# A change to a kernel

A Trainium2 kernel in raw Bass for eight cores. Each change is traced through the code before it is run; then its result is given, and at the end why.

## The inputs

From the reference program:

~~~python
kernel_name = 'mk_macaron_d1_jaxref_r8_aea259'
_drawn_inputs = setup_inputs
def setup_inputs(seed: int=0):
    np.random.seed(seed)
    _w = jnp.asarray
    def _L0_attn_setup():
        import jax, jax.numpy as jnp
        import numpy as np
        NUM_HEADS = 16
        key = jax.random.key(seed)
        ks = jax.random.split(key, 11)
        B, S, D = (4, 128, 128)
        M = 128
        hd = D // NUM_HEADS
        s = 0.02
        return {'x': jax.random.normal(ks[0], (B, S, D), jnp.float32), 'Wq': jax.random.normal(ks[1], (D, D), jnp.float32) * s, 'bq': jax.random.normal(ks[2], (D,), jnp.float32) * s, 'Wk': jax.random.normal(ks[3], (D, D), jnp.float32) * s, 'bk': jax.random.normal(ks[4], (D,), jnp.float32) * s, 'Wv': jax.random.normal(ks[5], (D, D), jnp.float32) * s, 'bv': jax.random.normal(ks[6], (D,), jnp.float32) * s, 'Wo': jax.random.normal(ks[7], (D, D), jnp.float32) * s, 'bo': jax.random.normal(ks[8], (D,), jnp.float32) * s, 'rel_k': jax.random.normal(ks[9], (2 * M + 1, hd), jnp.float32), 'rel_v': jax.random.normal(ks[10], (2 * M + 1, hd), jnp.float32)}
    _L0_attn_in = _L0_attn_setup()
    def _L0_ffn_setup():
        import jax, jax.numpy as jnp
        import numpy as np
        HIDDEN = 128
        INTER = 512
        key = jax.random.key(seed)
        k1, k2, k3, k4, k5 = jax.random.split(key, 5)
        hidden_states = jax.random.normal(k1, (4, 256, HIDDEN), dtype=jnp.float32)
        W1 = jax.random.normal(k2, (HIDDEN, INTER), dtype=jnp.float32) * (1.0 / np.sqrt(HIDDEN))
        b1 = jax.random.normal(k3, (INTER,), dtype=jnp.float32) * 0.02
        W2 = jax.random.normal(k4, (INTER, HIDDEN), dtype=jnp.float32) * (1.0 / np.sqrt(INTER))
        b2 = jax.random.normal(k5, (HIDDEN,), dtype=jnp.float32) * 0.02
        return {'hidden_states': hidden_states, 'W1': W1, 'b1': b1, 'W2': W2, 'b2': b2}
    _L0_ffn_in = _L0_ffn_setup()
    _d = {'L0_attn_x': _L0_attn_in['x'], 'L0_attn_Wq': _L0_attn_in['Wq'], 'L0_attn_bq': _L0_attn_in['bq'], 'L0_attn_Wk': _L0_attn_in['Wk'], 'L0_attn_bk': _L0_attn_in['bk'], 'L0_attn_Wv': _L0_attn_in['Wv'], 'L0_attn_bv': _L0_attn_in['bv'], 'L0_attn_Wo': _L0_attn_in['Wo'], 'L0_attn_bo': _L0_attn_in['bo'], 'L0_attn_rel_k': _L0_attn_in['rel_k'], 'L0_attn_rel_v': _L0_attn_in['rel_v'], 'L0_ffn_W1': _L0_ffn_in['W1'], 'L0_ffn_b1': _L0_ffn_in['b1'], 'L0_ffn_W2': _L0_ffn_in['W2'], 'L0_ffn_b2': _L0_ffn_in['b2']}
    _x0 = _d['L0_attn_x']
    _d['L0_attn_x'] = jax.random.normal(jax.random.fold_in(jax.random.key(seed), 1), (8, 512, 128), dtype=_x0.dtype)
    del _x0
    return _d
def setup_inputs(seed=0):
    import zlib
    import numpy as np
    out = dict(_drawn_inputs(seed))
    spreads = {}
    factors = {'L0_attn_Wq': 6.465,
     'L0_attn_bq': 8.0,
     'L0_attn_Wk': 8.0,
     'L0_attn_bk': 8.0,
     'L0_attn_Wv': 7.096,
     'L0_attn_bv': 8.0,
     'L0_attn_bo': 3.181,
     'L0_attn_rel_k': 5.117,
     'L0_ffn_b1': 5.104,
     'L0_ffn_b2': 3.433}
    for name, (base, spread) in spreads.items():
        noise = np.random.default_rng([zlib.crc32(name.encode()), seed]).standard_normal(out[name].shape)
        drawn = base * np.exp(spread * noise) if base else spread * noise
        out[name] = jnp.asarray(drawn.astype(out[name].dtype))
    for name, factor in factors.items():
        out[name] = (out[name] * factor).astype(out[name].dtype)
    return out
~~~

## The kernel

This version passes the check below. Parts that the changes do not touch are left out, as marked.

~~~python
from contextlib import ExitStack
import numpy as np
import concourse.bass as bass
from concourse import mybir
F32 = mybir.dt.float32
BF16 = mybir.dt.bfloat16
ALU = mybir.AluOpType
ACT = mybir.ActivationFunctionType
AX = mybir.AxisListType.X
CORES = 8
P = 128
S, D = 512, 128
H, HD = 16, 8
INTER = 512
REL = 128
NC = S // P
UQ = 32
UPG = P // UQ
UNITS = S // UQ
COLS = H * UQ
HALF_S = S // 2
EPS = 1e-5
SCALE = float(HD) ** -0.5
PAIRS = [(0, 0), (0, 1), (0, 2), (1, 0), (1, 1), (1, 2), (2, 0), (2, 1)]
PARTS = 3
NP = len(PAIRS)
Q_ROWS = [slice(0, 3), slice(3, 6), slice(6, 8)]
HALF = NP * HD
TR0, TRW = 512, 1024
NEARW = 2 * REL + 1
TV0 = 2 * P - 1
TVW = 3 * P
QUAD = 4
TILES = P // (QUAD * HD)
# ... lines 35 to 41 stand in the diff
def small_constants():
    p = np.arange(P)
    ident = np.eye(P, dtype=np.float32)
    part = np.zeros((P, PARTS), np.float32)
    part[p, [PAIRS[r % NP][1] for r in p]] = 1
    own = np.zeros((P, 2, QUAD), np.float32)
    own[p, p // 32 % 2, QUAD - 1 - (p % 32) // HD] = 1
    spread = np.zeros((P, 2, P), np.float32)
    gather = np.zeros((P, 2, P), np.float32)
    for h in range(H):
        quad, place, region = seat(h)
        for d in range(HD):
            spread[32 * quad + SUM_ROW + place, region, HD * h + d] = 1
            gather[32 * quad + HD * place + d, region, HD * h + d] = 1
    sel = np.zeros((P, 2, 3, 32), np.float32)
    for place in range(3):
        sel[p, p // HALF, place, HD * place + p % HD] = 1
    return np.ascontiguousarray(np.concatenate(
        [ident, part, own.reshape(P, -1), spread.reshape(P, -1), gather.reshape(P, -1), sel.reshape(P, -1)], axis=1))
def stack_constants():
    p, r = np.arange(P)[:, None], np.arange(P)[None, :]
    head, hp, pair = p % 32 // HD, r // HALF, np.array(PAIRS)[r % NP]
    same_d = p % HD == (r % HALF) // NP
    mats = [same_d & (head == 2 * al + hp) & (pair[:, :, 1] == i) for al in range(2) for i in range(PARTS)]
# ... lines 66 to 68 left out
CW = small_constants().shape[1]
# ... lines 70 to 73 left out
def build(nc, x, wqT, wkT, wvT, woT, bq, bk, bv, bo, relk_rows, relv, w1, b1, w2, b2, cst, stk, out):
    with ExitStack() as ctx:
        def sb(name, shape, dt=F32):
            return ctx.enter_context(nc.sbuf_tensor(name, shape, dt))
        def ps(name, shape):
            return ctx.enter_context(nc.psum_tensor(name, shape, F32))
        def sem(name):
            return ctx.enter_context(nc.semaphore(name))
        stack_q = nc.dram_tensor("stack_q", (3, H, HD, NP, S), BF16).ap()
        relv_ext = nc.dram_tensor("relv_ext", (2 * TV0 + 1, HD), F32).ap()
        w1_sb = sb("w1_sb", [P, INTER])
        w2_sb = sb("w2_sb", [P, NC, D])
# ... lines 86 to 94 stand in the diff
        own = cst_sb[:, C_OWN:C_SPREAD].rearrange("p (a b) -> p a b", a=2)
# ... lines 96 to 102 stand in the diff
        tv = sb("tv", [P, TVW * HD])
        x1 = sb("x1", [P, NC, D])
        xn3 = sb("xn3", [P, D])
        st4, mv4, rstd4 = sb("st4", [P, NC, 6]), sb("mv4", [P, NC, 2]), sb("rstd4", [P, NC])
        var4, var, minus_half = sb("var4", [P, NC]), sb("var", [P, 1]), sb("minus_half", [P, NC])
        st, mv, rstd = sb("st", [P, 6]), sb("mv", [P, 2]), sb("rstd", [P, 1])
        xn3T = sb("xn3T", [P, P])
        h3T = [sb(f"h3T{i}", [P, NC, P]) for i in range(2)]
        x2 = [sb(f"x2_{i}", [P, D]) for i in range(NC)]
        out_sb = [sb(f"out_sb{i}", [P, D]) for i in range(NC)]
        k2 = sb("k2", [P, H // 2, S], BF16)
        qh = sb("qh", [P, 2, H, P], BF16)
        qq = sb("qq", [P, 2, H, P], BF16)
        v_pad = sb("v_pad", [P, NC, H, 32])
        v_far = sb("v_far", [P, NC, H, 32])
        w = [sb(f"weights{i}", [P, NC, H, P]) for i in range(W_BUFS)]
        mtmp = sb("mtmp", [P, 2, H, UQ])
        mx = [sb(f"mx{i}", [P, COLS]) for i in range(2)]
        top = [sb(f"top{i}", [P, UPG]) for i in range(2)]
        mb = [sb(f"mb{i}", [P, COLS]) for i in range(2)]
        rown = sb("rown", [P, H, HALF])
        o_sb = sb("o_sb", [P, 2, P])
        rden, attT = sb("rden", [P, P]), sb("attT", [P, P])
        xn4 = [w[0][:, 0, NC * i:NC * i + NC, :] for i in range(2)]
        xnT = [w[0][:, 1, 0:NC, :].rearrange("p m t -> p (m t)"), xn2T[:]]
# ... lines 128 to 135 left out
        stk_f, qp, qe, qo, q_rest = room(2, [SEL_N * P // 2] + 3 * [PARTS * S // 2] + [S])
        stk_bf = stk_f.bitcast(BF16).rearrange("p (n r) -> p n r", n=SEL_N)
        kp, qp, qe, qo = (t.bitcast(BF16).rearrange("p (i s) -> p i s", i=PARTS) for t in (kp, qp, qe, qo))
        ps_s = ps("ps_s", [P, NC * COLS])
        ps_x = ps("ps_x", [P, 4 * 512])
        ps_m = ps_x[:, 0:512]
        ps_r = ps_x[:, 512:1024]
        def ps_o(G):
            return ps_x[:, 1024:1536] if G < NC - 1 else ps_s[:, 3 * COLS:4 * COLS]
        def post(G, i):
            if G == NC - 1:
                bank = (ps_s[:, 2 * COLS:3 * COLS], ps_s[:, 0:COLS], ps_s[:, COLS:2 * COLS], ps_m)[i]
                return bank[:, 0:P]
            return ps_x[:, 1536 + P * i:1536 + P * (i + 1)]
        x_loaded, cst_loaded, up_loaded, down_loaded = sem("x_loaded"), sem("cst_loaded"), sem("up_loaded"), sem("down_loaded")
        qkv_loaded, stk_loaded, relk_loaded = sem("qkv_loaded"), sem("stk_loaded"), sem("relk_loaded")
        ext_made, late_loaded, tv_loaded = sem("ext_made"), sem("late_loaded"), sem("tv_loaded")
        zeros_set, halves_set, zeroed, qeo_zeroed = sem("zeros_set"), sem("halves_set"), sem("zeroed"), sem("qeo_zeroed")
        ones_set, seats_set = sem("ones_set"), sem("seats_set")
        stats, var_made, rstds, xn_made = sem("stats"), sem("var_made"), sem("rstds"), sem("xn_made")
        transposed, xnT_made = sem("transposed"), sem("xnT_made")
        up_done, relu_done, down_done = sem("up_done"), sem("relu_done"), sem("down_done")
        half_made, xb_made, x1_made, x1_biased = sem("half_made"), sem("xb_made"), sem("x1_made"), sem("x1_biased")
        q_done, k_done, later_q_done, v_done = sem("q_done"), sem("k_done"), sem("later_q_done"), sem("v_done")
# ... lines 160 to 166 stand in the diff
        q_stored = sem("q_stored")
        q_ready = [sem(f"q_ready{g}") for g in range(NC)]
        scored, evacuated = sem("scored"), sem("evacuated")
        mtmp_made, maxed, max_known = sem("mtmp_made"), sem("maxed"), sem("max_known")
        max_turned, top_made, max_copied = sem("max_turned"), sem("top_made"), sem("max_copied")
        shifted, exped = sem("shifted"), sem("exped")
        rel_done = sem("rel_done")
        masked, w_read, o_done, o_copied = sem("masked"), sem("w_read"), sem("o_done"), sem("o_copied")
        compacted, rden_made, att_made = sem("compacted"), sem("rden_made"), sem("att_made")
        projected, x2_transposed = sem("projected"), sem("x2_transposed")
        x2_up_done, x2_down_done = sem("x2_up_done"), sem("x2_down_done")
        x2_made, x2_stats, x2_rstd, xn3_made = sem("x2_made"), sem("x2_stats"), sem("x2_rstd"), sem("xn3_made")
        x2_var, x2_biased = sem("x2_var"), sem("x2_biased")
        xn3T_made, h3_made, h3_last, fin_made = sem("xn3T_made"), sem("h3_made"), sem("h3_last"), sem("fin_made")
        out_stored = sem("out_stored")
        x_t = x.rearrange("(t p) d -> p t d", p=P)
        out_t = out.rearrange("(t p) d -> t p d", p=P)
        cst_loads = [(cst_sb[:, 0:C_SPREAD], cst[:, 0:C_SPREAD])]
        up_loads = [(w1_sb[:], w1), (b1_sb[:], b1)]
        relk_loads = [(relk_f, relk_rows)]
# ... lines 187 to 220 stand in the diff
                rows = slice(HALF * hp, HALF * hp + HALF)
                sp.dma_start(qh[rows, g % 2].rearrange("r (a hp) q -> r hp a q", hp=2)[:, hp],
                             stack_q[0].rearrange("(a hp) d c s -> hp (d c) a s", hp=2)[hp][:, :, q]
                             ).then_inc(q_ready[g], 16)
                sp.dma_start(qq[rows, g % 2], stack_q[1 + hp].rearrange("h d c s -> (d c) h s")[:, :, q]
                             ).then_inc(q_ready[g], 16)
        block = ctx.enter_context(nc.Block())
        @block.sync
        def _(sp):
            sp.dma_start(x_in, x_t).then_inc(x_loaded, 16)
            for loads, loaded in ((cst_loads, cst_loaded), (up_loads, up_loaded), (relk_loads, relk_loaded), (down_loads, down_loaded),
# ... lines 232 to 240 stand in the diff
            sp.dma_start(relv_ext[mid + NEARW:, :],
                         bass.AP(relv.tensor, 2 * REL * HD, [[0, mid], [1, HD]])).then_inc(ext_made, 16)
            sp.wait_ge(ext_made, 48)
            sp.dma_start(tv[:], bass.AP(relv_ext.tensor, 0, [[HD, P], [1, TVW * HD]])).then_inc(tv_loaded, 16)
            for n, cols in enumerate(LATER):
                for i, pairs in enumerate(Q_ROWS):
                    sp.wait_ge(even_odd[n], 2 * (i + 1))
                    for k, src in enumerate((qp, qe, qo)):
                        sp.dma_start(stack_q[k].rearrange("h d c s -> (h d) c s")[:, pairs, cols],
                                     src[:, i:i + 1, cols].to_broadcast([P, len(range(NP)[pairs]), cols.stop - cols.start])
                                     ).then_inc(q_stored, 16)
                if n == 0:
                    sp.wait_ge(q_stored, N_STORED)
                    load_queries(sp, 1)
            sp.wait_ge(q_stored, 2 * N_STORED)
            for g in range(2, NC):
                sp.wait_ge(scored, NC * UPG * (g - 1))
                load_queries(sp, g)
            for G in range(NC):
                sp.wait_ge(fin_made, G + 1)
                sp.dma_start(out_t[G], out_sb[G][:]).then_inc(out_stored, 16)
            sp.wait_ge(out_stored, 16 * NC)
        @block.tensor
        def _(pe):
            def transpose_half(i, hf):
                for m in (2 * hf, 2 * hf + 1):
                    pe.wait_ge(xn_made, NC * i + m + 1)
                    bank = ps_s[:, HALF_S * hf:HALF_S * hf + HALF_S] if i else ps_x[:, 512 * hf:512 * hf + HALF_S]
                    mm = pe.transpose(bank[:, P * (m % 2):P * (m % 2) + P], xn4[i][:, m, :], ident)
                mm.then_inc(transposed, 1)
            def warm(n, bank):
                for _ in range(n):
                    pe.matmul(bank, zeros[:, 0:P], zeros[:], start=True, stop=True)
            def stack_queries(i):
                pe.wait_ge(q_part[i], 1)
                for beta in range(4):
                    for b in range(4):
                        mm = pe.matmul(ps_x[:, 512 * b + P * beta:512 * b + P * beta + P],
                                       stk_bf[32 * b:32 * b + 32, SEL_R + PARTS * beta + i, :], qp[32 * b:32 * b + 32, i, 0:P],
                                       start=(i == 0 and beta == 0), stop=(i == PARTS - 1 and beta == 3), skip_group_check=True)
                if i == PARTS - 1:
                    mm.then_inc(q_stacked, 1)
            def stack_keys(hf):
                for i in range(PARTS):
                    pe.wait_ge(k_part[i], hf + 1)
                    for al in range(2):
                        for b in range(4):
                            mm = pe.matmul((ps_s, ps_x)[hf][:, 512 * b + HALF_S * al:512 * b + HALF_S * (al + 1)],
                                           stk_bf[32 * b:32 * b + 32, SEL_K + PARTS * al + i, :],
                                           kp[32 * b:32 * b + 32, i, HALF_S * hf:HALF_S * (hf + 1)],
                                           start=(i == 0 and al == 0), stop=(i == PARTS - 1 and al == 1), skip_group_check=True)
# ... lines 292 to 309 stand in the diff
                if j == 0 and g > 0 and 0 in chunks:
                    pe.wait_ge(q_ready[g], 64)
                for c in chunks:
                    if c % 2 == 0:
                        at_least(pe, evacuated, 2 * t + c // 2 - 1)
                    bank = ps_s[:, COLS * c:COLS * c + COLS]
                    for a in range(H // 2):
                        pe.matmul(bank[:, 2 * UQ * a:2 * UQ * (a + 1)], k2[:, a, P * c:P * c + P],
                                  qh[:, g % 2, 2 * a:2 * a + 2, UQ * j:UQ * j + UQ],
                                  start=(a == 0), stop=False, skip_group_check=True)
                    if abs(c - g) <= 1:
                        cols = bank.rearrange("p (h q) -> p h q", h=H)
                        for q in range(0, UQ, 2):
                            j0 = P * (c - g) - UQ * j - q + TR0
                            mm = pe.matmul(cols[:, :, q:q + 2], tr[:, j0:j0 + P],
                                           qq[:, g % 2, :, UQ * j + q:UQ * j + q + 2],
                                           start=False, stop=(q == UQ - 2), skip_group_check=True)
                    else:
                        j0 = TRW - P if c > g else 0
                        mm = pe.matmul(bank, tr[:, j0:j0 + P], qq[:, g % 2, :, UQ * j:UQ * j + UQ],
                                       start=False, stop=True, skip_group_check=True)
                    mm.then_inc(scored, 1)
            def turn(u):
                pe.wait_ge(maxed, u + 1)
                at_least(pe, max_copied, u)
                for b in range(UPG):
                    mm = pe.transpose(ps_m[:, P * b:P * b + P], mx[u % 2][:, P * b:P * b + P], ident)
                mm.then_inc(max_turned, 1)
            def spread_max(u):
                pe.wait_ge(top_made, u + 1)
                for b in range(UPG):
                    mm = pe.transpose(ps_m[:, P * b:P * b + P], top[u % 2][:, b:b + 1].to_broadcast([P, P]), ident)
                mm.then_inc(max_known, 1)
            def values(G, chunks):
                first, last = CHUNK_HALVES[G][0][0], CHUNK_HALVES[G][1][-1]
                pe.wait_ge(exped, UPG * (G + 1) + (1 if G == NC - 1 and last in chunks else 0))
                if first in chunks:
# ... lines 347 to 350 left out
                    if G == 0:
                        for laid in v_laid:
                            pe.wait_ge(laid, 4)
                for c in chunks:
                    v = v_far if abs(c - G) > 1 else v_pad
                    for n, h in enumerate(BY_QUADRANT):
                        quad, _, region = seat(h)
                        mm = pe.matmul(ps_o(G)[32 * quad:32 * quad + 32, P * region:P * region + P], v[:, c, h, :],
                                       w[G % W_BUFS][:, c, h, :], start=(c == first and n < 4), stop=False,
                                       skip_group_check=True)
                if last in chunks:
                    mm.then_inc(w_read, 1)
            def relative(u):
                G, j = divmod(u, UPG)
# ... lines 365 to 370 stand in the diff
                    at_least(pe, masked, 2 * G)
                near = [c for c in range(NC) if abs(c - G) <= 1]
                for op in range(UQ // ROWQ * j, UQ // ROWQ * (j + 1)):
                    for c in near:
                        for jj in range(TILES):
                            q0 = ROWQ * op + QUAD * jj
                            i0 = P * (c - G) - q0 + TV0 - (QUAD - 1)
                            mm = pe.matmul(ps_r[32 * jj:32 * jj + 32, H * QUAD * op:H * QUAD * (op + 1)],
                                           tv[:, HD * i0:HD * (i0 + QUAD)], w[G % W_BUFS][:, c, :, q0:q0 + QUAD],
                                           start=(c == near[0]), stop=(c == near[-1]))
                mm.then_inc(rel_done, 1)
            def select(G):
                pe.wait_ge(masked, 2 * (G + 1))
                for n in range(0, H, 4):
                    for pair in range(2):
                        for h in BY_QUADRANT[n:n + 4]:
                            quad, place, region = seat(h)
                            cols = ps_o(G)[32 * quad:32 * quad + 32, P * region:P * region + P]
                            mm = pe.matmul(cols.rearrange("p (o a r) -> p o a r", a=2, r=2 * QUAD)[:, :, pair],
                                           sel[:, pair, place, :], rown[:, h].rearrange("p (o r) -> p o r", r=2 * QUAD),
                                           start=False, stop=(region == 1 and pair == 1), skip_group_check=True)
                mm.then_inc(o_done, 1)
            def compact(G):
# ... lines 394 to 396 left out
                for n, rows in enumerate((spread, gather)):
                    for region in range(2):
                        mm = pe.matmul(post(G, n), rows[:, region, :], o_sb[:, region, :],
                                       start=(region == 0), stop=(region == 1))
                    mm.then_inc(compacted, 1)
            def project(G):
                pe.wait_ge(att_made, G + 1)
                pe.matmul(post(G, 0), attT[:], wo_sb[:], start=True, stop=True).then_inc(projected, 1)
# ... lines 405 to 407 left out
            def up(G):
                pe.wait_ge(xn3T_made, G + 1)
                for i in range(NC):
                    mm = pe.matmul(post(G, i), w1_sb[:, P * i:P * i + P], xn3T[:], start=True, stop=True)
                    if i == NC - 1 or G == NC - 1:
                        mm.then_inc(x2_up_done, 1)
            def down(G):
                if G < NC - 1:
                    pe.wait_ge(h3_made, G + 1)
                for i in range(NC):
                    if G == NC - 1:
                        pe.wait_ge((h3_made, h3_last)[i % 2], (G + 1, 1)[i % 2] + i // 2)
                    mm = pe.matmul(post(G, 0), h3T[G % 2][:, i, :], w2_sb[:, i, :], start=(i == 0), stop=(i == NC - 1))
                mm.then_inc(x2_down_done, 1)
# ... lines 422 to 426 left out
            for hf in range(2):
                pe.wait_ge(xnT_made, hf + 1)
                for i in range(NC):
                    mm = pe.matmul(ps_s[:, HALF_S * (NC * hf + i):HALF_S * (NC * hf + i + 1)], w1_sb[:, P * i:P * i + P],
                                   xnT[0][:, HALF_S * hf:HALF_S * (hf + 1)], start=True, stop=True)
                    if i % 2 == 1:
                        mm.then_inc(up_done, 1)
            pe.wait_ge(down_loaded, 16 * len(down_loads))
            for hf in range(2):
                pe.wait_ge(relu_done, hf + 1)
                for m in (2 * hf, 2 * hf + 1):
                    for i in range(NC):
                        mm = pe.matmul(ps_x[:, 512 * (2 + hf) + P * (m % 2):512 * (2 + hf) + P * (m % 2) + P],
                                       hT[:, i, P * m:P * m + P], w2_sb[:, i, :], start=(i == 0), stop=(i == NC - 1))
                mm.then_inc(down_done, 1)
            pe.wait_ge(qkv_loaded, 16 * len(qkv_loads))
            for hf in range(2):
                warm(WARM_NORM[hf], ps_x[:, S * hf:S * hf + S])
                transpose_half(1, hf)
                pe.wait_ge(xnT_made, 2 + hf + 1)
                if hf == 0:
                    pe.matmul(ps_s[:, S:S + HALF_S], wq_sb[:], xnT[1][:, 0:HALF_S], start=True, stop=True).then_inc(q_done, 1)
                pe.matmul(ps_s[:, S * (2 + hf):S * (2 + hf) + HALF_S], wk_sb[:],
                          xnT[1][:, HALF_S * hf:HALF_S * (hf + 1)], start=True, stop=True).then_inc(k_done, 1)
# ... lines 451 to 453 left out
                stack_queries(i)
            pe.wait_ge(q_left, 1)
            pe.wait_ge(k_left, 2)
            warm(WARM_SPLIT, ps_s[:, 0:S])
# ... lines 458 to 470 stand in the diff
            project_later_queries()
            project_values()
            scores(1, (0, 1))
# ... lines 474 to 584 left out
        def _(act):
            def copy_half(i, hf):
                act.wait_ge(transposed, 2 * i + hf + 1)
                bank = ps_s[:, HALF_S * hf:HALF_S * hf + HALF_S] if i else ps_x[:, 512 * hf:512 * hf + HALF_S]
                act.copy(xnT[i][:, HALF_S * hf:HALF_S * (hf + 1)], bank).then_inc(xnT_made, 1)
            def evacuate(t, pair):
# ... lines 591 to 596 left out
                dst = w[g % W_BUFS][:, 2 * pair:2 * pair + 2, :, UQ * j:UQ * j + UQ].rearrange("p c h q -> p (c h) q")
                src = ps_s[:, 2 * COLS * pair:2 * COLS * (pair + 1)].rearrange("p (a q) -> p a q", q=UQ)
                act.copy(dst, src).then_inc(evacuated, 1)
# ... lines 600 to 605 left out
            def copy_max(u):
                act.wait_ge(max_known, u + 1)
                at_least(act, shifted, u - 1)
                act.copy(mb[u % 2][:], ps_m).then_inc(max_copied, 1)
            def copy_o(G):
                act.wait_ge(o_done, G + 1)
                at_least(act, compacted, 2 * G)
                act.copy(o_sb[:].rearrange("p r q -> p (r q)"), ps_o(G)[:, 0:2 * P]).then_inc(o_copied, 1)
            def copy_x2(G):
                act.wait_ge(x2_transposed, G + 1)
                act.copy(xn3T[:], post(G, 0)).then_inc(xn3T_made, 1)
# ... lines 617 to 628 left out
            for hf in range(2):
                for i in range(NC):
                    act.wait_ge(up_done, 2 * hf + i // 2 + 1)
                    ins = act.activation(hT[:, i, HALF_S * hf:HALF_S * (hf + 1)],
                                         ps_s[:, HALF_S * (NC * hf + i):HALF_S * (NC * hf + i + 1)], ACT.Relu,
                                         bias=b1_sb[:, i:i + 1])
                ins.then_inc(relu_done, 1)
            act.wait_ge(tr_step, 8)
            for n in range(2):
                rows, a, z = slice(HALF * n, HALF * n + HALF), TR0 - REL + n, TR0 + REL + n
                act.copy(tr[rows, 0:a], tr[rows, a:a + 1].to_broadcast([HALF, a])).then_inc(tr_step, 1)
                act.copy(tr[rows, z + 1:TRW], tr[rows, z:z + 1].to_broadcast([HALF, TRW - z - 1])).then_inc(tr_step, 1)
            def upper_queries():
                act.wait_ge(q_done, 1)
                act.activation(qp[:, 0, 0:HALF_S], ps_s[:, S:S + HALF_S], ACT.Identity, bias=bq_sb[:, 0:1]).then_inc(q_part[0], 1)
            def middle_queries():
                act.wait_ge(q_left, 1)
                act.copy(qp[:, 1, 0:HALF_S], q_rest[:, 0:HALF_S]).then_inc(q_part[1], 1)
            def upper_keys(hf):
                act.wait_ge(k_done, hf + 1)
                act.activation(kp[:, 0, HALF_S * hf:HALF_S * (hf + 1)], ps_s[:, S * (2 + hf):S * (2 + hf) + HALF_S],
                               ACT.Identity, bias=bk_sb[:, 0:1]).then_inc(k_part[0], 1)
            def middle_keys(hf):
# ... lines 652 to 669 stand in the diff
            act.wait_ge(qkv_loaded, 16 * len(qkv_loads))
            copy_half(1, 0)
            upper_queries()
            upper_keys(0)
            copy_half(1, 1)
            middle_queries()
# ... lines 676 to 685 stand in the diff
            later_queries()
# ... lines 687 to 694 stand in the diff
            evacuate(3, 0)
            evacuate(3, 1)
            copy_max(1)
            evacuate(4, 0)
# ... lines 699 to 765 left out
        def _(dve):
            def moments(i, src, chunks):
                lo, hi = chunks[0], chunks[-1] + 1
                n0 = 2 * NC * i + 2 * lo
                for m in chunks:
                    dve.bn_stats(st4[:, m, :], src[:, m, :]).then_inc(stats, 1)
# ... lines 772 to 775 left out
                dve.tensor_scalar(var4[:, lo:hi], mv4[:, lo:hi, 1], EPS, None, ALU.add).then_inc(var_made, 1)
            def normalise(i, src, chunks):
                dve.wait_ge(rstds, 1 if i == 0 else 2 + chunks[0] // 2)
                for m in chunks:
                    dve.tensor_scalar(xn4[i][:, m, :], src[:, m, :], mv4[:, m, 0:1], rstd4[:, m:m + 1],
                                      ALU.subtract, ALU.mult).then_inc(xn_made, 1)
            def first_residual(hf):
                dve.wait_ge(down_done, hf + 1)
                dve.wait_ge(xb_made, 1)
                dve.scalar_tensor_tensor(out=x1[:, 2 * hf:2 * hf + 2, :],
                                         in0=ps_x[:, 512 * (2 + hf):512 * (2 + hf) + HALF_S].rearrange("p (m d) -> p m d", m=2),
                                         scalar=0.5, in1=xb[:, 2 * hf:2 * hf + 2, :],
                                         op0=ALU.mult, op1=ALU.add).then_inc(x1_made, 1)
            def left_queries():
                dve.wait_ge(q_part[0], 1)
                dve.scalar_tensor_tensor(out=q_rest[:, 0:HALF_S], in0=ps_s[:, S:S + HALF_S], scalar=bq_sb[:, 0:1],
                                         in1=qp[:, 0, 0:HALF_S], op0=ALU.add, op1=ALU.subtract).then_inc(q_left, 1)
            def left_keys(hf):
                cols = slice(HALF_S * hf, HALF_S * (hf + 1))
                dve.wait_ge(k_part[0], hf + 1)
                dve.scalar_tensor_tensor(out=k_rest[:, cols], in0=ps_s[:, S * (2 + hf):S * (2 + hf) + HALF_S],
                                         scalar=bk_sb[:, 0:1], in1=kp[:, 0, cols],
                                         op0=ALU.add, op1=ALU.subtract).then_inc(k_left, 1)
            def lower_queries():
                dve.wait_ge(q_part[1], 1)
                dve.tensor_tensor(qp[:, 2, 0:P], q_rest[:, 0:P], qp[:, 1, 0:P], ALU.subtract).then_inc(q_part[2], 1)
            def lower_keys(hf):
# ... lines 803 to 815 stand in the diff
                for parity in parities:
                    own_cols = rown[:].rearrange("p h (o j q) -> p h o j q", j=2, q=QUAD)[:, :, :, parity]
                    keep = own[:, parity, :].unsqueeze(1).unsqueeze(1).to_broadcast([P, H, P // ROWQ, QUAD])
                    dve.tensor_tensor(own_cols, ps_r.rearrange("p (o h q) -> p h o q", h=H, q=QUAD), keep,
# ... lines 820 to 857 left out
            def second_residual(G):
                dve.wait_ge(projected, G + 1)
                dve.wait_ge(x1_biased, 1)
                dve.tensor_tensor(x2[G][:], post(G, 0), x1[:, G, :], ALU.add).then_inc(x2_made, 1)
            def second_moments(G):
# ... lines 863 to 867 left out
                dve.tensor_scalar(var[:], mv[:, 1:2], EPS, None, ALU.add).then_inc(x2_var, 1)
# ... lines 869 to 873 left out
            def finish(G):
                dve.wait_ge(x2_down_done, G + 1)
                dve.wait_ge(x2_biased, G + 1)
                dve.scalar_tensor_tensor(out=out_sb[G][:], in0=post(G, 0), scalar=0.5, in1=x2[G][:],
                                         op0=ALU.mult, op1=ALU.add).then_inc(fin_made, 1)
            dve.memset(zeros[:], 0.0).then_inc(zeros_set, 1)
            dve.memset(qh[:, 0].rearrange("p h q -> p (h q)").bitcast(F32), 0.0).then_inc(zeroed, 1)
            dve.memset(qq[:, 0].rearrange("p h q -> p (h q)").bitcast(F32), 0.0).then_inc(zeroed, 1)
# ... lines 882 to 886 left out
            dve.tensor_copy(relk_part, relk_f).then_inc(tr_step, 1)
            dve.wait_ge(tr_step, 1)
            dve.tensor_tensor(relk_rest, relk_f, relk_part, ALU.subtract).then_inc(tr_step, 1)
            dve.tensor_scalar(relk_mix, relk_part, part[:, 0:1], None, ALU.mult).then_inc(tr_step, 1)
            dve.wait_ge(tr_step, 3)
            dve.tensor_copy(relk_part, relk_rest).then_inc(tr_step, 1)
            dve.wait_ge(tr_step, 4)
            dve.tensor_tensor(relk_rest, relk_rest, relk_part, ALU.subtract).then_inc(tr_step, 1)
            dve.scalar_tensor_tensor(out=relk_mix, in0=relk_part, scalar=part[:, 1:2], in1=relk_mix,
                                     op0=ALU.mult, op1=ALU.add).then_inc(tr_step, 1)
            dve.wait_ge(tr_step, 6)
            for n in range(2):
                rows, j0 = slice(HALF * n, HALF * n + HALF), TR0 - REL + n
                dve.scalar_tensor_tensor(out=tr[rows, j0:j0 + NEARW], in0=relk_rest[rows], scalar=part[rows, 2:3],
                                         in1=relk_mix[rows], op0=ALU.mult, op1=ALU.add).then_inc(tr_step, 1)
            first_residual(0)
            dve.wait_ge(x1_made, 1)
            moments(1, x1, range(0, 2))
            first_residual(1)
            normalise(1, x1, range(0, 2))
            dve.wait_ge(x1_made, 2)
            moments(1, x1, range(2, 4))
            normalise(1, x1, range(2, 4))
            dve.wait_ge(qkv_loaded, 16 * len(qkv_loads))
            left_queries()
            left_keys(0)
# ... lines 913 to 922 stand in the diff
                    dve.wait_ge(x2_up_done, NC + i)
                    dve.tensor_scalar(h3T[(NC - 1) % 2][:, i, :], post(NC - 1, i), b1_sb[:, i:i + 1], 0.0, ALU.add,
                                      ALU.max).then_inc(h3_last, 1)
# ... lines 926 to 934 stand in the diff
            top_of(1)
            unit_max(2)
            shift(0, (slice(0, NC),))
            pair_max(3)
            unit_max(3)
            top_of(2)
            shift(1, (slice(0, NC),))
# ... lines 942 to 944 left out
            shift(2, (slice(0, NC),))
# ... lines 946 to 949 left out
            shift(3, (slice(0, NC),))
            top_of(5)
            unit_max(6)
            shift(4, (slice(0, NC),))
            pair_max(7)
            shift(5, (slice(0, NC),))
# ... lines 956 to 1023 left out
        def _(pool):
            def root(norm, lo, hi):
                pool.wait_ge(var_made, norm)
                pool.tensor_tensor(rstd4[:, lo:hi], var4[:, lo:hi], minus_half[:, lo:hi], ALU.pow).then_inc(rstds, 1)
            def later_block(n):
                cols = LATER[n]
                for i in range(PARTS):
                    pool.wait_ge(q_part[i] if i < 2 else q_low, n + 1)
                    for k, dst in enumerate((qe, qo)):
                        pool.tensor_copy(dst[:, i, cols].rearrange("p (s two) -> p s two", two=2)[:, :, k],
                                         qp[:, i, cols].rearrange("p (s two) -> p s two", two=2)[:, :, k]
                                         ).then_inc(even_odd[n], 1)
                    if i == 1:
                        pool.tensor_tensor(qp[:, 2, cols], q_rest[:, cols], qp[:, 1, cols], ALU.subtract).then_inc(q_low, 1)
# ... lines 1038 to 1044 stand in the diff
            pool.memset(qh[:, 1].rearrange("p h q -> p (h q)").bitcast(F32), 0.0).then_inc(zeroed, 1)
            pool.wait_ge(down_loaded, 16 * len(down_loads))
            pool.tensor_scalar(b2_half[:], b2_sb[:], 0.5, None, ALU.mult).then_inc(half_made, 1)
            pool.wait_ge(half_made, 1)
            pool.wait_ge(x_loaded, 16)
            pool.tensor_tensor(xb, x_in, b2_half[:].unsqueeze(1).to_broadcast([P, NC, D]),
                               ALU.add).then_inc(xb_made, 1)
            pool.wait_ge(ones_set, 2)
            for dst in (v_pad, v_far):
                for place in range(4):
                    lo, hi, step = (place, 12, 3) if place < 3 else (12, H, 1)
                    c1 = SUM_ROW + place % 3
                    ins = pool.memset(dst[:, :, lo:hi:step, c1:c1 + 1], 1.0)
            ins.then_inc(seats_set, 1)
            for dst in (qe, qo):
                pool.memset(dst.rearrange("p i s -> p (i s)").bitcast(F32), 0.0).then_inc(qeo_zeroed, 1)
            for hf in range(2):
                root(2 + hf, 2 * hf, 2 * hf + 2)
            pool.wait_ge(qeo_zeroed, 2)
# ... lines 1064 to 1076 stand in the diff
            def bias_x2(G):
                pool.wait_ge(xn3_made, G + 1)
                pool.tensor_tensor(x2[G][:], x2[G][:], b2_half[:], ALU.add).then_inc(x2_biased, 1)
            for G in range(NC):
# ... lines 1081 to 1084 left out
def kernel(**inputs):
    import concourse.bacc as bacc
    from concourse.bass_utils import run_bass_kernel_spmd
    a = {k.removeprefix("L0_"): np.asarray(v) for k, v in inputs.items()}
    def rows(v):
        return np.broadcast_to(v, (P, v.shape[0]))
# ... lines 1091 to 1097 stand in the diff
    }
    shared = {k: np.ascontiguousarray(v) for k, v in shared.items()}
    maps = [{"x": np.ascontiguousarray(a["attn_x"][c]), **shared} for c in range(CORES)]
    nc = bacc.Bacc("TRN2", target_bir_lowering=False, num_devices=CORES)
    args = [nc.dram_tensor(k, v.shape, mybir.dt.from_np(v.dtype), kind="ExternalInput").ap()
            for k, v in maps[0].items()]
    out = nc.dram_tensor("out", (S, D), F32, kind="ExternalOutput").ap()
    build(nc, *args, out)
    r = run_bass_kernel_spmd(nc, maps, core_ids=list(range(CORES)))
    return np.stack([r.results[c]["out"] for c in range(CORES)])
~~~

## The check

Each version is built for the chip and then run in the instruction-level simulator with its race detector on. The run must end, and the outputs must be finite and agree with the reference within bounds. A version can fail by a data race, a semaphore race, a deadlock, NaN or inf, wrong values, a read of memory that it has not written, or a refusal by the build. The simulator fills memory that was never written with NaN and refuses most reads of bytes that still belong to an earlier tile.

## Change 1, to the kernel above

~~~diff
--- before.py
+++ after.py
@@ -35,7 +35,7 @@
 ROWQ = QUAD * TILES
 SUM_ROW = 3 * HD
 W_BUFS = 3
-WARM_NORM, WARM_SPLIT, WARM_END = (7, 3), 3, 4
+WARM_NORM, WARM_SPLIT, WARM_END = (7, 3), 8, 4
 def seat(h):
     return (h // 3, h % 3, 0) if h < 12 else (h - 12, 0, 1)
 BY_QUADRANT = sorted(range(H), key=lambda h: (seat(h)[2], seat(h)[1], seat(h)[0]))
@@ -86,9 +86,9 @@
         wq_sb, wk_sb, wv_sb, wo_sb = (sb(n, [P, D]) for n in ("wq_sb", "wk_sb", "wv_sb", "wo_sb"))
         b1_sb = sb("b1_sb", [P, NC])
         bq_sb, bk_sb = sb("bq_sb", [P, 1]), sb("bk_sb", [P, 1])
-        bv_sb, bo_sb, b2_sb = sb("bv_sb", [P, D]), sb("bo_sb", [P, D]), sb("b2_sb", [P, D])
+        bv_sb, bo_sb, b2_sb = sb("bv_sb", [P, 1]), sb("bo_sb", [P, D]), sb("b2_sb", [P, D])
         b2_half = sb("b2_half", [P, D])
-        relv_far = sb("relv_far", [P, 2, HD])
+        relv_far = sb("relv_far", [P, NC, HD])
         cst_sb = sb("cst_sb", [P, CW])
         ident = cst_sb[:, 0:P]
         part = cst_sb[:, C_PART:C_OWN]
@@ -96,7 +96,7 @@
         spread = cst_sb[:, C_SPREAD:C_SPREAD + 2 * P].rearrange("p (a b) -> p a b", a=2)
         gather = cst_sb[:, C_SPREAD + 2 * P:C_SEL].rearrange("p (a b) -> p a b", a=2)
         sel = cst_sb[:, C_SEL:CW].rearrange("p (a b c) -> p a b c", a=2, b=3)
-        ones_row = sb("ones_row", [1, P])
+        bias_row = sb("bias_row", [P, D])
         xn2T = sb("xn2T", [P, S])
         zeros = sb("zeros", [P, S], BF16)
         tr = sb("tr", [P, TRW], BF16)
@@ -160,7 +160,8 @@
         k_part, q_part = [[sem(f"{n}_part{i}") for i in range(PARTS)] for n in "kq"]
         k_left, q_left, later_q, later_q_left = sem("k_left"), sem("q_left"), sem("later_q"), sem("later_q_left")
         q_low, even_odd = sem("q_low"), [sem("even_odd1"), sem("even_odd2")]
-        tr_step, ones_made = sem("tr_step"), sem("ones_made")
+        tr_step = sem("tr_step")
+        bias_row_done, bias_row_made, bias_summed = sem("bias_row_done"), sem("bias_row_made"), sem("bias_summed")
         q_stacked, k_stacked = sem("q_stacked"), sem("k_stacked")
         q_cast_act, q_cast_dve, k_cast_act, k_cast_dve = sem("q_cast_act"), sem("q_cast_dve"), sem("k_cast_act"), sem("k_cast_dve")
         v_laid = [sem("v_pad_laid"), sem("v_far_laid")]
@@ -187,34 +188,33 @@
         down_loads = [(w2_sb[:], w2.rearrange("(c p) d -> p c d", p=P)), (b2_sb[:], b2)]
         qkv_loads = [(wk_sb[:], wkT), (wq_sb[:], wqT), (bk_sb[:], bk), (bq_sb[:], bq), (wv_sb[:], wvT), (bv_sb[:], bv)]
         late_loads = [(cst_sb[:, C_SPREAD:CW], cst[:, C_SPREAD:CW]), (bo_sb[:], bo), (wo_sb[:], woT)]
-        N_LATE = len(late_loads) + 2
+        N_LATE = len(late_loads) + NC
         def at_least(e, s, n):
             if n > 0:
                 e.wait_ge(s, n)
-        def lay_values(copy, n):
-            src, dst = ps_x[:, 512 * (2 + n):512 * (3 + n)].rearrange("p (c d) -> p c d", c=NC), (v_pad, v_far)[n]
+        def lay_values(n):
+            src, dst = ps_x[:, 512 * (2 + n):512 * (3 + n)].rearrange("p (c h d) -> p c h d", c=NC, d=HD), (v_pad, v_far)[n]
             for place in range(4):
                 lo, hi, step = (place, 12, 3) if place < 3 else (12, H, 1)
                 c0 = HD * (place % 3)
-                copy(dst[:, :, lo:hi:step, c0:c0 + HD],
-                     src.rearrange("p c (h d) -> p c h d", d=HD)[:, :, lo:hi:step, :]).then_inc(v_laid[n], 1)
+                yield dst[:, :, lo:hi:step, c0:c0 + HD], src[:, :, lo:hi:step, :]
         LAST_HALVES = [slice(NC // 2, NC), slice(0, NC // 2)]
         CHUNK_HALVES = [((0, 1), (2, 3))] * (NC - 1) + [((2, 3), (0, 1))]
         LATER = [slice(P, 2 * P), slice(2 * P, S)]
         N_STORED = 16 * 3 * PARTS
-        def cast_queries(copy, share, of_heads, q):
+        def cast_queries(copy, share, of_heads):
             rows = slice(HALF * share, HALF * share + HALF)
-            src = ps_x[rows].rearrange("r (h q) -> r h q", h=H)[:, :, q]
+            src = ps_x[rows].rearrange("r (h q) -> r h q", h=H)
             if of_heads:
-                return copy(qh[rows, 0, :, q].rearrange("r (a hp) q -> r hp a q", hp=2)[:, share],
+                return copy(qh[rows, 0].rearrange("r (a hp) q -> r hp a q", hp=2)[:, share],
                             src.rearrange("r (a hp) q -> r hp a q", hp=2)[:, share])
-            return copy(qq[rows, 0, :, q].rearrange("r h (q two) -> r two h q", two=2)[:, share],
+            return copy(qq[rows, 0].rearrange("r h (q two) -> r two h q", two=2)[:, share],
                         src.rearrange("r h (q two) -> r two h q", two=2)[:, share])
-        QUERY_HALVES = [slice(0, HALF), slice(HALF, P)]
+        K_SHARE = [4, 6]
         def cast_keys(copy, share, hf):
-            bank = (ps_s, ps_x)[hf][:, 1024 * share:1024 * share + 1024]
-            return copy(k2[:, 4 * share:4 * share + 4, HALF_S * hf:HALF_S * (hf + 1)],
-                        bank.rearrange("p (a s) -> p a s", a=4))
+            pairs = (slice(0, K_SHARE[hf]), slice(K_SHARE[hf], H // 2))[share]
+            bank = (ps_s, ps_x)[hf].rearrange("p (a s) -> p a s", s=HALF_S)
+            return copy(k2[:, pairs, HALF_S * hf:HALF_S * (hf + 1)], bank[:, pairs])
         def load_queries(sp, g):
             q = slice(P * g, P * g + P)
             for hp in range(2):
@@ -232,9 +232,9 @@
                                   ([(stk_f, stk)], stk_loaded), (qkv_loads, qkv_loaded), (late_loads, late_loaded)):
                 for dst, src in loads:
                     sp.dma_start(dst, src).then_inc(loaded, 16)
-            for n in range(2):
-                sp.dma_start(relv_far[:, n, :],
-                             bass.AP(relv.tensor, n * 2 * REL * HD, [[0, P], [1, HD]])).then_inc(late_loaded, 16)
+            for c in range(NC):
+                sp.dma_start(relv_far[:, c, :],
+                             bass.AP(relv.tensor, c // 2 * 2 * REL * HD, [[0, P], [1, HD]])).then_inc(late_loaded, 16)
             mid = TV0 - REL
             sp.dma_start(relv_ext[mid:mid + NEARW, :], relv).then_inc(ext_made, 16)
             sp.dma_start(relv_ext[0:mid, :], bass.AP(relv.tensor, 0, [[0, mid], [1, HD]])).then_inc(ext_made, 16)
@@ -292,18 +292,14 @@
                 mm.then_inc(k_stacked, 1)
             def project_later_queries():
                 pe.matmul(ps_r[:, 0:HALF_S], wq_sb[:], xnT[1][:, HALF_S:S], start=True, stop=True).then_inc(later_q_done, 1)
+                pe.wait_ge(late_loaded, 16 * N_LATE)
+                pe.matmul(ps_r[:, HALF_S:HALF_S + P], bv_sb[:].to_broadcast([P, P]), wo_sb[:],
+                          start=True, stop=True).then_inc(bias_row_done, 1)
             def project_values():
-                pe.wait_ge(late_loaded, 16 * N_LATE)
-                pe.wait_ge(ones_made, 1)
                 for n in range(2):
-                    bank = ps_x[:, 512 * (2 + n):512 * (3 + n)]
                     for c in range(NC):
-                        cols = bank[:, P * c:P * c + P]
-                        pe.matmul(cols, xnT[1][:, P * c:P * c + P], wv_sb[:], start=True, stop=False)
-                        mm = pe.matmul(cols, ones_row[:], bv_sb[0:1, :], start=False, stop=(n == 0))
-                        if n == 1:
-                            ends = relv_far[0:1, c // 2, :].unsqueeze(1).to_broadcast([1, H, HD])
-                            mm = pe.matmul(cols.rearrange("p (h d) -> p h d", d=HD), ones_row[:], ends, start=False, stop=True)
+                        mm = pe.matmul(ps_x[:, 512 * (2 + n) + P * c:512 * (2 + n) + P * c + P], xnT[1][:, P * c:P * c + P],
+                                       wv_sb[:], start=True, stop=True)
                     mm.then_inc(v_done, 1)
             def scores(t, chunks):
                 g, j = divmod(t, UPG)
@@ -365,6 +361,7 @@
                 pe.wait_ge(exped, u + 1)
                 if u == 0:
                     pe.wait_ge(later_q, 1)
+                    pe.wait_ge(bias_row_made, 1)
                     pe.wait_ge(tv_loaded, 16)
                     pe.wait_ge(late_loaded, 16 * N_LATE)
                 if j == 0:
@@ -458,13 +455,11 @@
             stack_keys(0)
             pe.wait_ge(q_cast_act, 2)
             pe.wait_ge(q_cast_dve, 2)
+            stack_keys(1)
             pe.wait_ge(tr_step, TR_STEPS)
             pe.wait_ge(k_cast_act, 1)
             pe.wait_ge(k_cast_dve, 1)
             scores(0, (0, 1))
-            pe.wait_ge(q_cast_act, 4)
-            pe.wait_ge(q_cast_dve, 4)
-            stack_keys(1)
             pe.wait_ge(k_cast_act, 2)
             pe.wait_ge(k_cast_dve, 2)
             scores(0, (2, 3))
@@ -652,18 +647,24 @@
                 cols = slice(HALF_S * hf, HALF_S * (hf + 1))
                 act.wait_ge(k_left, hf + 1)
                 act.copy(kp[:, 1, cols], k_rest[:, cols]).then_inc(k_part[1], 1)
-            def query_casts(q):
+            def query_cast(of_heads):
                 act.wait_ge(q_stacked, 1)
-                for of_heads in (True, False):
-                    cast_queries(act.copy, 0, of_heads, q).then_inc(q_cast_act, 1)
+                cast_queries(act.copy, 0, of_heads).then_inc(q_cast_act, 1)
             def key_cast(hf):
                 act.wait_ge(k_stacked, hf + 1)
                 cast_keys(act.copy, 0, hf).then_inc(k_cast_act, 1)
             def later_queries():
                 act.wait_ge(later_q_done, 1)
                 act.activation(q_rest[:, HALF_S:S], ps_r[:, 0:HALF_S], ACT.Identity, bias=bq_sb[:, 0:1]).then_inc(later_q, 1)
+                act.wait_ge(bias_row_done, 1)
+                act.copy(bias_row[:], ps_r[:, HALF_S:HALF_S + P]).then_inc(bias_row_made, 1)
                 act.wait_ge(later_q, 1)
                 act.copy(qp[:, 0, HALF_S:S], q_rest[:, HALF_S:S]).then_inc(q_part[0], 1)
+            def near_values():
+                act.wait_ge(seats_set, 1)
+                act.wait_ge(v_done, 1)
+                for dst, src in lay_values(0):
+                    act.copy(dst, src).then_inc(v_laid[0], 1)
             def later_middle():
                 act.wait_ge(later_q_left, 1)
                 act.copy(qp[:, 1, HALF_S:S], q_rest[:, HALF_S:S]).then_inc(q_part[1], 1)
@@ -676,10 +677,10 @@
             middle_keys(0)
             upper_keys(1)
             act.wait_ge(zeroed, ZEROED)
-            query_casts(QUERY_HALVES[0])
+            query_cast(True)
+            middle_keys(1)
+            query_cast(False)
             key_cast(0)
-            middle_keys(1)
-            query_casts(QUERY_HALVES[1])
             key_cast(1)
             evacuate(0, 0)
             evacuate(0, 1)
@@ -687,8 +688,7 @@
             evacuate(1, 0)
             evacuate(1, 1)
             later_middle()
-            act.wait_ge(v_done, 2)
-            lay_values(act.copy, 1)
+            near_values()
             evacuate(2, 0)
             evacuate(2, 1)
             copy_max(0)
@@ -803,13 +803,19 @@
                 cols = slice(HALF_S * hf, HALF_S * (hf + 1))
                 dve.wait_ge(k_part[1], hf + 1)
                 dve.tensor_tensor(kp[:, 2, cols], k_rest[:, cols], kp[:, 1, cols], ALU.subtract).then_inc(k_part[2], 1)
-            def query_casts(q):
+            def query_cast(of_heads):
                 dve.wait_ge(q_stacked, 1)
-                for of_heads in (True, False):
-                    cast_queries(dve.tensor_copy, 1, of_heads, q).then_inc(q_cast_dve, 1)
+                cast_queries(dve.tensor_copy, 1, of_heads).then_inc(q_cast_dve, 1)
             def key_cast(hf):
                 dve.wait_ge(k_stacked, hf + 1)
                 cast_keys(dve.tensor_copy, 1, hf).then_inc(k_cast_dve, 1)
+            def far_values():
+                dve.wait_ge(seats_set, 1)
+                dve.wait_ge(late_loaded, 16 * N_LATE)
+                dve.wait_ge(v_done, 2)
+                for dst, src in lay_values(1):
+                    ends = relv_far[:].unsqueeze(2).to_broadcast(list(src.shape))
+                    dve.tensor_tensor(dst, src, ends, ALU.add).then_inc(v_laid[1], 1)
             def mask(G, parities):
                 dve.wait_ge(rel_done, UPG * (G + 1))
                 at_least(dve, o_done, G)
@@ -913,10 +919,10 @@
             lower_queries()
             lower_keys(0)
             left_keys(1)
-            query_casts(QUERY_HALVES[0])
+            query_cast(True)
+            lower_keys(1)
+            query_cast(False)
             key_cast(0)
-            lower_keys(1)
-            query_casts(QUERY_HALVES[1])
             key_cast(1)
             def relu_rest():
                 for i in (1, 3):
@@ -926,9 +932,7 @@
             pair_max(0)
             unit_max(0)
             pair_max(1)
-            dve.wait_ge(seats_set, 1)
-            dve.wait_ge(v_done, 1)
-            lay_values(dve.tensor_copy, 0)
+            far_values()
             top_of(0)
             unit_max(1)
             pair_max(2)
@@ -1038,7 +1042,6 @@
             pool.memset(minus_half[:], -0.5).then_inc(halves_set, 1)
             pool.memset(v_pad[:], 0.0).then_inc(ones_set, 1)
             pool.memset(v_far[:], 0.0).then_inc(ones_set, 1)
-            pool.memset(ones_row[:], 1.0).then_inc(ones_made, 1)
             pool.wait_ge(halves_set, 1)
             root(1, 0, NC)
             pool.wait_ge(xn_made, NC)
@@ -1064,13 +1067,16 @@
             later_block(0)
             pool.wait_ge(late_loaded, 16 * N_LATE)
             pool.wait_ge(xn_made, 2 * NC)
-            pool.tensor_tensor(x1[:], x1[:], bo_sb[:].unsqueeze(1).to_broadcast([P, NC, D]),
-                               ALU.add).then_inc(x1_biased, 1)
             pool.wait_ge(later_q, 1)
             pool.wait_ge(q_part[0], 2)
             pool.tensor_tensor(q_rest[:, HALF_S:S], q_rest[:, HALF_S:S], qp[:, 0, HALF_S:S],
                                ALU.subtract).then_inc(later_q_left, 1)
             later_block(1)
+            pool.wait_ge(bias_row_made, 1)
+            pool.tensor_tensor(bo_sb[:], bo_sb[:], bias_row[:], ALU.add).then_inc(bias_summed, 1)
+            pool.wait_ge(bias_summed, 1)
+            pool.tensor_tensor(x1[:], x1[:], bo_sb[:].unsqueeze(1).to_broadcast([P, NC, D]),
+                               ALU.add).then_inc(x1_biased, 1)
             def root_x2(G):
                 pool.wait_ge(x2_var, G + 1)
                 pool.tensor_tensor(rstd[:], var[:], minus_half[:, 0:1], ALU.pow).then_inc(x2_rstd, 1)
@@ -1091,7 +1097,7 @@
     shared = {
         "wqT": a["attn_Wq"].T, "wkT": a["attn_Wk"].T, "wvT": a["attn_Wv"].T, "woT": a["attn_Wo"].T,
         "bq": a["attn_bq"].reshape(P, 1), "bk": a["attn_bk"].reshape(P, 1),
-        "bv": rows(a["attn_bv"]), "bo": rows(a["attn_bo"]),
+        "bv": a["attn_bv"].reshape(P, 1), "bo": rows(a["attn_bo"]),
         "relk_rows": np.concatenate([np.repeat(a["attn_rel_k"].T, NP, axis=0)] * 2, axis=0), "relv": a["attn_rel_v"],
         "w1": a["ffn_W1"], "b1": a["ffn_b1"].reshape(NC, P).T, "w2": a["ffn_W2"], "b2": rows(a["ffn_b2"]),
         "cst": small_constants(), "stk": stack_constants(),
~~~

### Trace

1. Hunks in order.
 - `WARM_SPLIT` 3→8.
 - `bv_sb` becomes [P,1], `relv_far` [P,NC,HD]; `ones_row` is replaced by `bias_row` [P,D].
 - `ones_made` goes; `bias_row_done`, `bias_row_made`, `bias_summed` arrive.
 - `N_LATE` becomes 3+4=7. `lay_values` becomes a generator, `cast_queries` loses `q`, `K_SHARE=[4,6]` sets the key split.
 - Four `relv_far` loads replace two.
 - PE: a bias matmul goes into `ps_r[:, 256:384]`; `project_values` loses its bias rows and its `late_loaded` wait; `relative(0)` gains a `bias_row_made` wait.
 - PE: `stack_keys(1)` moves ahead of `scores(0,(0,1))`.
 - ACT: one cast per kind, `bias_row` copy, `near_values`. DVE: the same casts, `far_values`.
 - Pool: no `ones_row` memset; the x1 bias moves after `later_block(1)`.
 - Host: `bv` is reshaped to (P,1).

2. Query casts. Each engine now calls `query_cast(True)` and `query_cast(False)`, so `q_cast_act` and `q_cast_dve` end at 2. PE waits for 2 and 2 before `stack_keys(1)`, which overwrites all four banks of `ps_x`. The old second wait for 4 is removed with the old increments. The source `ps_x[rows]` has 16×128=2048 columns, and `[:, share]` picks 8 heads (or 64 queries) on both sides. ACT takes rows 0–63 and DVE rows 64–127: the same banks in different quadrants, which the Trainium skill's PSUM page allows. Closed.

3. Could the new order deadlock?
 - ACT: cast, `middle_keys(1)` (needs `k_left` 2), cast, `key_cast(0)`, `key_cast(1)`.
 - DVE: `left_keys(1)` comes before its cast, giving `k_left` 2; `lower_keys(1)` needs `k_part[1]` 2 from ACT's `middle_keys(1)`.
 - PE: `stack_keys(0)` needs `k_part` 1 each, already made. `stack_keys(1)` needs `k_part` 2 each and casts 2/2. All of these precede any wait on `k_stacked`. No cycle.

4. Key casts. `ps_s` or `ps_x` splits into 8 pairs of 256 columns, two to a bank. At hf=0, ACT reads pairs 0–3 (banks 0,1) and DVE 4–7 (banks 2,3). At hf=1, ACT reads 0–5 (banks 0–2) and DVE 6–7 (bank 3). No bank is shared. `stack_keys` puts pair 2b+al at column 512b+256al, which is the same index. `.rearrange` is called here on the tensor itself rather than on a slice; the language describes `tensor.rearrange(...)` as a way to get an access pattern. Closed with slight doubt.

5. `scores(0,(0,1))` writes `ps_s` banks 0,1 after `k_cast_act` 1 and `k_cast_dve` 1, so `key_cast(0)` has read them. It reads `k2` columns 0–255, while `key_cast(1)` writes 256–511. `scores(0,(2,3))` waits for count 2 on both. Closed. The longer `warm(WARM_SPLIT, ps_s[:, 0:S])` still follows `k_left` 2 and `q_left` 1, and bank 0's last reader, `copy_half(1,1)`, was awaited through `xnT_made` 4.

6. Bias algebra. The bias matmul gives, on every output partition, the sum over k of bv[k]·woT[k,n]. Attention weights are normalised by `rden`, so a constant bv added to every value contributes exactly bv before the projection; adding bv·woT afterwards is equal. `v_pad` and `v_far` both lose bv, so near and far chunks agree. `attT` rows are in HD*h+d order by `gather`, which matches bv. Values are right.

7. Far ends. The DMA offset `c // 2 * 2 * REL * HD` evaluates left to right: 0, 0, 2048, 2048, the first and last rows of `relv`. `relv_far[:].unsqueeze(2)` is [P,4,1,8], broadcast to `src.shape`=[P,4,4,8] for each place (heads 0,3,6,9 … and 12–15). The add takes one PSUM input and one SBUF input, which VectorE may do. `late_loaded` 112 = 16×7 is awaited in `far_values`. Closed.

8. `lay_values` destinations. Both users wait `seats_set` 1, which follows the zero memsets through `ones_set` 2. `v_laid[0]` gets four ACT increments and `v_laid[1]` four DVE ones; `values` waits 4 on each. `v_done` 1 and 2 belong to separate banks, 2 and 3 of `ps_x`, so ACT reads bank 2 while PE fills bank 3. `project_values` overwrites those banks after both key casts. Closed.

9. Pool tail. `bo_sb` is read after `late_loaded` 112; `bias_row` after `bias_row_made` 1; the sum is awaited by `bias_summed` 1 before x1 is updated; x1's earlier readers are covered by `xn_made` 2·NC. `second_residual` still waits `x1_biased` 1. `later_middle` needs `later_q_left`, which Pool issues before waiting on the bias row. No cycle. SBUF shrinks: `bv_sb` loses far more than `relv_far` gains.

10. The bias matmul's neighbours. PE issues `pe.matmul(ps_r[:, 0:HALF_S], ...).then_inc(later_q_done, 1)`, then `pe.wait_ge(late_loaded, 16 * N_LATE)`, then `pe.matmul(ps_r[:, HALF_S:HALF_S + P], ...)`. `ps_r` is `ps_x[:, 512:1024]`, exactly one 2 KiB bank. ACT runs `act.wait_ge(later_q_done, 1)` and then reads `ps_r[:, 0:HALF_S]`. What keeps that read apart from the second matmul's write to the same bank?
 - `later_q_done` is raised by the first matmul only.
 - `late_loaded` comes from DMAs that do not depend on ACT.
 - `later_q` is raised by the read, but PE waits on it only in `relative(0)`.
 - ACT waits `bias_row_done` only after its read has been issued.
 So nothing orders the ACT read with the PE write, in either direction. The bytes are disjoint (columns 0–255 against 256–383), but the bank and all four quadrants are shared. The Trainium skill's PSUM page says a TensorE write with a ScalarE read in one bank × quadrant collides even at disjoint columns.

11. Could timing hide it? ACT reaches `later_queries` after `evacuate(0,0)` and `evacuate(0,1)`, by when PE may have finished both matmuls if the late loads have landed. If they land later, the write may meet the read. No semaphore enforces either case. The printed code elsewhere guards whole banks: `up_done` is raised after both halves of a bank, PE waits `xnT_made` 3 before transposing into the other half of `ps_s` bank 0, and `post` spreads the last group over four banks where reads overlap writes. The new matmul breaks that pattern.

12. Is the start flag a further fault? `start=True` on columns 256–383 clears written-bits of the bank, but the later-query group is already complete and its data stays. `relative(0)` waits `later_q` and `bias_row_made` before reusing the bank. No value is lost.

13. Weighing. Order, counts, shapes and algebra all close. The remaining fault is the unordered same-bank pair on `ps_r`: ACT's later-query read and PE's bias-row matmul. A detector working on bytes alone, or on actual overlap in time, could let it through. The forecast is a data race in the form of a PSUM bank conflict.

Verdict before the run: it fails with a data race (chance of passing: 36 in 100).

### Result

The version failed with a data race.

~~~text
PsumBankConflict: PSUM bank conflict (core 0): Activation READ(ps_x) and the earlier PE WRITE(ps_x) both use PSUM bank 5, partitions 0-31, and nothing orders them: the earlier instruction is PE instruction #217 and engine Activation is only synchronized with PE instructions through #216.
Prior Instruction I-385 :  PE Matmult wait:S[late_loaded]>=112 out=[dt.float32@ps_x_set+768:[[2048, 128], [1, 128]]] in=[dt.float32@wo_sb_set:[[128, 128], [1, 128]], dt.float32@bv_sb_set:[[1, 128], [0, 128]]] start_tensor_calc=True stop_tensor_calc=True tile_size=(128, 128) tile_position=(0, 0)  update:S[bias_row_done]++1
Current Instruction I-2599 : ACT Activation wait:S[later_q_done]>=1 out=[dt.float32@weights2_set+3712:[[8192, 128], [1, 256]]] in=[dt.float32@ps_x_set+512:[[2048, 128], [1, 256]], dt.float32@bq_sb_set:[[1, 128], [1, 1]], 1, 0] func=ActivationFunctionType.Identity  update:S[later_q]++1
~~~

## Trying a fix

Step 10 found this: bank 5 is `ps_r`, offset 768 is the bias matmul (PE #217), and `later_q_done` covers only #216, the later-query matmul. A repair can order Activation's read against that write; `later_q`, raised by the read, already exists for PE to await.

~~~diff
--- before.py
+++ after.py
@@ -294,4 +294,5 @@
                 pe.matmul(ps_r[:, 0:HALF_S], wq_sb[:], xnT[1][:, HALF_S:S], start=True, stop=True).then_inc(later_q_done, 1)
                 pe.wait_ge(late_loaded, 16 * N_LATE)
+                pe.wait_ge(later_q, 1)
                 pe.matmul(ps_r[:, HALF_S:HALF_S + P], bv_sb[:].to_broadcast([P, P]), wo_sb[:],
                           start=True, stop=True).then_inc(bias_row_done, 1)
~~~

The bias matmul now starts after Activation's read has completed, and the second read already waits for `bias_row_done`. The new risk is a cycle: Activation reaches `later_queries` after `evacuate(0, 0)` and `evacuate(0, 1)`, which need only scores issued earlier on PE, and `later_q` is raised before the wait for the bias row. No count changes. A fault hidden behind the first, perhaps in lines left out, is the main doubt. Chance of passing: 87 in 100.

The patched version passed the check.

The run confirms that awaiting `later_q` before the bias matmul clears the conflict and brings no deadlock; the patched version was not run on a chip. The patch cures the fault. With it, PE holds the bias matmul and `project_values()` until ACT has read. The wait and bias matmul could instead follow `project_values()`; that order was not run. The forecast's "need only scores issued earlier on PE" guesses at left-out lines of `evacuate`.

## Why change 1 failed

The deciding rule, in the message and in the Trainium skill's PSUM page, is that two engines must be kept apart per bank × quadrant, not per address. Before the change one matmul wrote `ps_r` here, so the read had no neighbour in the bank. By the skill page, a chip whose two accesses overlap in time raises `PSUM_COLLISION` and may return wrong data; this version was not run on a chip.

The trace in hindsight. Step 10 decided it, and the message confirms its pair. Step 13 left open whether a detector might miss disjoint bytes or require overlap in time; the result settles that it reports an unordered pair in one bank and quadrant. Step 4 held a slight doubt about `.rearrange` on the tensor itself; the build reached the simulator, and the patched version leaves that line as it is. Step 11's timing, late loads against ACT's arrival, remains likely reasoning that no run on a chip shows.

To carry over. When an access to a PSUM bank is added, such as a second matmul beside a result that another engine reads, check that it is ordered, before or after, against every access of another engine that shares a 32-partition quadrant of that bank with it, even where the columns do not overlap.
